# A change to a kernel

A Trainium2 kernel in Tile for eight cores. Each change is traced through the code before it is run; then its result is given, and at the end why.

## The inputs

From the reference program:

~~~python
kernel_name = 'mk_macaron_d1_jaxref_r8_a8f6b9'
_drawn_inputs = setup_float32
def setup_float32(seed: int=0):
    np.random.seed(seed)
    _w = jnp.asarray
    def _L0_attn_setup():
        import jax, jax.numpy as jnp
        import numpy as np
        B, L = (2, 512)
        D_MODEL, D_INNER, D_STATE, D_CONV, DT_RANK = (128, 256, 16, 4, 64)
        EPS = 1e-05
        key = jax.random.key(0)
        ks = jax.random.split(key, 8)
        s = lambda k, shape, scale=0.02: jax.random.normal(k, shape, jnp.float32) * scale
        A_init = jnp.tile(jnp.arange(1, D_STATE + 1, dtype=jnp.float32), (D_INNER, 1))
        return {'x': jax.random.normal(ks[0], (B, L, D_MODEL), jnp.float32), 'W_in': s(ks[1], (D_MODEL, 2 * D_INNER)), 'conv_w': s(ks[2], (D_INNER, D_CONV), 0.2), 'conv_b': jnp.zeros((D_INNER,), jnp.float32), 'W_x': s(ks[3], (D_INNER, DT_RANK + 2 * D_STATE)), 'W_dt': s(ks[4], (DT_RANK, D_INNER), 0.1), 'b_dt': jnp.full((D_INNER,), -4.6, jnp.float32), 'A_log': jnp.log(A_init), 'D_skip': jnp.ones((D_INNER,), jnp.float32), 'W_out': s(ks[5], (D_INNER, D_MODEL)), 'ln_g': jnp.ones((D_MODEL,), jnp.float32), 'ln_b': jnp.zeros((D_MODEL,), jnp.float32)}
    _L0_attn_in = _L0_attn_setup()
    def _L0_ffn_setup():
        import jax, jax.numpy as jnp
        import numpy as np
        B, S, DIM, FFN, E = (4, 256, 128, 512, 8)
        key = jax.random.key(0)
        k0, k1, k2, k3 = jax.random.split(key, 4)
        scale = 0.02
        return {'hidden_states': jax.random.normal(k0, (B, S, DIM), jnp.float32), 'router_w': jax.random.normal(k1, (DIM, E), jnp.float32) * scale, 'router_b': jnp.zeros((E,), jnp.float32), 'w1': jax.random.normal(k2, (E, DIM, 2 * FFN), jnp.float32) * scale, 'w2': jax.random.normal(k3, (E, FFN, DIM), jnp.float32) * scale}
    _L0_ffn_in = _L0_ffn_setup()
    _d = {'L0_attn_x': _L0_attn_in['x'], 'L0_attn_W_in': _L0_attn_in['W_in'], 'L0_attn_conv_w': _L0_attn_in['conv_w'], 'L0_attn_conv_b': _L0_attn_in['conv_b'], 'L0_attn_W_x': _L0_attn_in['W_x'], 'L0_attn_W_dt': _L0_attn_in['W_dt'], 'L0_attn_b_dt': _L0_attn_in['b_dt'], 'L0_attn_A_log': _L0_attn_in['A_log'], 'L0_attn_D_skip': _L0_attn_in['D_skip'], 'L0_attn_W_out': _L0_attn_in['W_out'], 'L0_attn_ln_g': _L0_attn_in['ln_g'], 'L0_attn_ln_b': _L0_attn_in['ln_b'], 'L0_ffn_router_w': _L0_ffn_in['router_w'], 'L0_ffn_router_b': _L0_ffn_in['router_b'], 'L0_ffn_w1': _L0_ffn_in['w1'], 'L0_ffn_w2': _L0_ffn_in['w2']}
    _x0 = _d['L0_attn_x']
    _d['L0_attn_x'] = jax.random.normal(jax.random.fold_in(jax.random.key(0), 1), (2, 1024, 128), dtype=_x0.dtype)
    del _x0
    return _d
def setup_float32(seed=0):
    import zlib
    import numpy as np
    out = dict(_drawn_inputs(seed))
    spreads = {'L0_attn_conv_b': (0.0, 0.1),
     'L0_attn_b_dt': (-4.599999904632568, 0.6),
     'L0_attn_D_skip': (1.0, 0.2),
     'L0_attn_ln_g': (1.0, 0.2),
     'L0_attn_ln_b': (0.0, 0.1),
     'L0_ffn_router_b': (0.0, 0.8)}
    factors = {'L0_attn_W_x': 8.0,
     'L0_attn_W_dt': 8.0,
     'L0_attn_A_log': 8.0,
     'L0_ffn_router_w': 8.0,
     'L0_ffn_w1': 8.0,
     'L0_ffn_w2': 8.0}
    for name, (base, spread) in spreads.items():
        noise = np.random.default_rng([zlib.crc32(name.encode()), seed]).standard_normal(out[name].shape)
        drawn = base * np.exp(spread * noise) if base else spread * noise
        out[name] = jnp.asarray(drawn.astype(out[name].dtype))
    for name, factor in factors.items():
        out[name] = (out[name] * factor).astype(out[name].dtype)
    return out
def setup_inputs():
    return {k: jnp.asarray(v).astype(jnp.bfloat16) for k, v in setup_float32(0).items()}
~~~

## The kernel

This version passes the check below. Lines that stand in the diff are not repeated here, as marked.

~~~python
import concourse.bass as bass
from concourse import mybir
from concourse.libnrt import (
    PhysicalAddress,
    get_dma_mask_from_physical,
    logical_to_physical_core_id,
)
from concourse.kernels.custom_comms.operand import DstId, remote_transfer
F32 = mybir.dt.float32
F16 = mybir.dt.float16
BF = mybir.dt.bfloat16
U32 = mybir.dt.uint32
I32 = mybir.dt.int32
ACTF = mybir.ActivationFunctionType
ALU = mybir.AluOpType
POOL = mybir.EngineType.Pool
PEE = mybir.EngineType.PE
P = 128
T = 256
NE = 8
S = 16
SH = 8
BL = 64
NOV = 3
NB = NE + NOV
SLOTS = NB * BL
NG = NE // 2 + NOV
# ... lines 28 to 33 stand in the diff
        "L0_attn_A_log": (("core_b", "hbm"), None),
    }
def phys_of(arm, rank):
    base = arm.logical - arm.logical % 8
    return logical_to_physical_core_id(base + rank, arm.node_id_4, trn_type="TRN2")
def engines(ps, pds, per):
    taken, out = 0, []
    for pd in pds:
        free = get_dma_mask_from_physical(ps, pd) & ~taken
        mine = [e for e in range(ENG) if free >> e & 1][:per]
        assert len(mine) == per
        m = sum(1 << e for e in mine)
        taken |= m
        out.append(m)
    return out
def send(tcc, arm, moves, sem, per):
    ps = arm.pa.phys
    pds = [phys_of(arm, r) for r, _, _ in moves]
    masks = engines(ps, pds, per)
    tr = []
    for (r, src, dst), pd, m in zip(moves, pds, masks):
        pa = PhysicalAddress.from_phys(pd)
        tr.append(
            remote_transfer(
                dst_ids=[DstId(rid=pa.rid, pnc=pa.pnc)],
                dma_engine_mask=m,
                remote_sem=sem.sem,
                src=src,
                dst=dst,
            )
        )
    tcc.remote_dma_fused(tr)
def kernel(tc, ins, outs):
    nc = tc.nc
    with (
# ... lines 69 to 75 stand in the diff
    V, A, G, PE, SP = nc.vector, nc.scalar, nc.gpsimd, nc.tensor, nc.sync
    full = lambda t: t[tuple(slice(None) for _ in t.shape)]
    g = lambda k: full(ins["L0_attn_" + k])
    r = lambda k: full(ins["L0_ffn_" + k])
    out = full(outs[0])
    def st(name, shape, dt=F16):
        return sb.tile(shape, dt, name=name)
    def psum(name):
        return tc.tile_pool(name=name, bufs=1, space=bass.MemoryType.PSUM)
# ... lines 85 to 97 stand in the diff
        SP.dma_start(out=w1[:, e:e + 2, :], in_=r("w1")[e:e + 2].rearrange("e p f -> p e f"))
    for e in range(0, NE, 2):
        SP.dma_start(out=w2[:, e:e + 2], in_=r("w2")[e:e + 2].rearrange("e (p k) d -> p e k d", k=4))
    w_in = st("w_in", [P, 512], BF)
    SP.dma_start(out=w_in[:], in_=g("W_in"))
    cw = st("cw", [P, 256, 4], BF)
    SP.dma_start(out=cw[:], in_=g("conv_w").partition_broadcast(P))
    w_x = st("w_x", [P, 2, 96], BF)
    SP.dma_start(out=w_x[:], in_=g("W_x").rearrange("(h p) c -> p h c", p=P))
    w_dt = st("w_dt", [64, 256], BF)
    SP.dma_start(out=w_dt[:], in_=g("W_dt"))
    a_log = st("a_log", [P, SH], BF)
    for hf in range(2):
        SP.dma_start(out=a_log[hf * 64:(hf + 1) * 64, :], in_=g("A_log")[:, hf * SH:(hf + 1) * SH])
    w_out = st("w_out", [P, 2, P], BF)
    SP.dma_start(out=w_out[:], in_=g("W_out").rearrange("(h p) c -> p h c", p=P))
    vecs = st("vecs", [2, 3, P], BF)
    for i, k in enumerate(("conv_b", "b_dt", "D_skip")):
        SP.dma_start(out=vecs[:, i, :], in_=g(k).rearrange("(h p) -> h p", p=P))
    ln_g = st("ln_g", [P, P], BF)
# ... lines 118 to 131 stand in the diff
    iota8 = st("iota8", [P, NE], U32)
    G.iota(iota8[:], pattern=[[1, NE]], base=0, channel_multiplier=0)
    e64 = st("e64", [P, 2, NE])
    G.iota(e64[:, 0, :], pattern=[[BL, NE]], base=0, channel_multiplier=0, **imprecise)
# ... lines 136 to 144 stand in the diff
    G.iota(iota3[:], pattern=[[1, NOV]], base=0, channel_multiplier=0, **imprecise)
# ... lines 146 to 153 stand in the diff
    halo = st("halo", [2, 2, 2, P])
    dtA = st("dtA", [P, 4, T], F32)
    UA = st("UA", [P, 4, 2, 64])
    BA = st("BA", [P, 4, 2, S])
# ... lines 158 to 208 stand in the diff
        mi = rot.tile([P, 2, 8], U32, name="mi")
        oh = rot.tile([P, 2, NE], F16, name="oh")
        for j in range(2):
            V.max(mx[:, j, :], lg[:, j, :])
        for j in range(2):
# ... lines 214 to 235 stand in the diff
        for tgt, base in ((cs, False), (cq, True)):
            for j in range(2):
                if base:
                    mm(tgt[:, j, :], ones16[:], e64[:, 0, :], True, False)
# ... lines 240 to 245 stand in the diff
        V.tensor_scalar(ov[:], cnt, (1.0 - 1e-3) / BL, RM, ALU.mult, ALU.add)
        V.tensor_tensor_scan(out=inc[:], data0=nrm8[:], data1=ov[:], initial=0.0, op0=ALU.add, op1=ALU.add)
        V.scalar_tensor_tensor(out=dd[:], in0=ov[:], scalar=float(-BL), in1=dconst[:], op0=ALU.mult, op1=ALU.add)
        V.scalar_tensor_tensor(out=dd[:], in0=inc[:], scalar=float(BL), in1=dd[:], op0=ALU.mult, op1=ALU.add)
        gq = rot.tile([P, 2, NE], F32, name="gq")
        V.scalar_tensor_tensor(out=gq[:], in0=cs, scalar=float(BL), in1=dd[:].unsqueeze(1).to_broadcast([P, 2, NE]),
                               op0=ALU.is_ge, op1=ALU.mult)
        V.tensor_tensor(out=gq[:], in0=cq, in1=gq[:], op=ALU.add)
        V.tensor_tensor(out=gq[:], in0=gq[:], in1=oh[:], op=ALU.mult)
# ... lines 255 to 262 stand in the diff
        ef = rot.tile([1, NOV], F32, name="ef")
# ... lines 264 to 290 stand in the diff
            else:
                w = w1[:, bass.ds(ev[b - NE], 1), half * 512:(half + 1) * 512].rearrange("p a f -> p (a f)")
            return w.rearrange("p (m k) -> p k m", k=4)[:, k, :]
        def w2_of(b, k):
            if b < NE:
                return w2[:, b, k, :]
            return w2[:, bass.ds(ev[b - NE], 1), k, :].rearrange("p a d -> p (a d)")
        hh = rot.tile([P, NB, 4, BL], F16, name="hh", bufs=1)
        def up(step):
            qs = [bank(), bank()]
            n = len(step) * 256
            for half in range(2):
                for i, b in enumerate(step):
                    for k in range(4):
                        c = (4 * i + k) * BL
                        yield lambda c=c, b=b, half=half, k=k: mm(
                            qs[half][:, c:c + BL], w1_of(b, half, k), xs[:, b * BL:(b + 1) * BL])
            def evac():
                sa = rot.tile([P, 512], F16, name="sa")
                A.activation(sa[:, 0:n], qs[0][:, 0:n], ACTF.Silu)
# ... lines 311 to 316 stand in the diff
                f()
        def mix(main, side, every):
            n = 0
            for f in main:
                f()
                n += 1
                if n % every == 0:
                    f2 = next(side, None)
                    if f2 is not None:
                        f2()
        def chain(*steps):
            for s_ in steps:
# ... lines 329 to 362 stand in the diff
        def bb():
# ... lines 364 to 384 stand in the diff
        for arm in tc.SwitchCoreId([POOL], n=256):
# ... lines 386 to 398 stand in the diff
                mm(pc[:, h * 512 + sft:h * 512 + T], Wk[:, k, h * P:(h + 1) * P], xT[:, 0:T - sft], k == 3, False)
        hT = st("hT", [P, 4])
        ph = acc()
# ... lines 402 to 413 stand in the diff
            A.activation(xc[:, h, :], pc[:, h * 512:h * 512 + T], ACTF.Silu, bias=cols[:, 0, h:h + 1])
        A.activation(sz[:].rearrange("p a b -> p (a b)"), pz[:, 0:512], ACTF.Silu)
        A.preload_act_table_set(LNEXP)
        pd = acc()
        for h in range(2):
            mm(pd[0:96, 0:T], w_x[:, h, :], xc[:, h, :], h == 0, h == 1)
        dbl = st("dbl", [96, T])
        V.tensor_copy(dbl[:], pd[0:96, 0:T])
        pB = acc()
        for j in range(2):
            for h in range(2):
                mm(pB[:, j * S:(j + 1) * S], xc[:, h, j * P:(j + 1) * P], w_x[:, h, 64:80], h == 0, h == 1)
        BT = st("BT", [P, 2, S])
        V.tensor_copy(BT[:].rearrange("p a b -> p (a b)"), pB[:, 0:2 * S])
        for arm in tc.SwitchCoreId([POOL], n=256):
            rank = arm.logical % 8
            q, die = rank % 4, rank & 4
# ... lines 431 to 437 stand in the diff
        lx = st("lx", [P, 2, T], F32)
# ... lines 439 to 476 stand in the diff
            rank = arm.logical % 8
            q, die = rank % 4, rank & 4
            for hf in range(2):
                send(tcc, arm, [(die + p, dt[(p % 2) * 64:(p % 2) * 64 + 64, p // 2, :],
                                 dtA[hf * 64:hf * 64 + 64, q, :]) for p in range(4)], s_dt, 4)
        make_bd(1, 0)
        for arm in tc.SwitchCoreId([POOL], n=256):
            rank = arm.logical % 8
            q, die = rank % 4, rank & 4
            send(tcc, arm, [(die + p, UT[:, p].rearrange("p j c -> p (j c)"), UA[:, q].rearrange("p j c -> p (j c)"))
# ... lines 487 to 535 stand in the diff
            send(tcc, arm, [(die + p, ys[:, p, :], Y[(q % 2) * 64:(q % 2) * 64 + 64, q // 2, :]) for p in range(4)], s_y, 4)
# ... lines 537 to 551 stand in the diff
                                   op0=ALU.subtract, op1=ALU.mult)
        for j in range(2):
# ... lines 554 to 561 stand in the diff
    xlo = st("xlo", [P, 2, P])
    with tc.collective(replica_groups=[list(range(8))], sems=7,
                       shared_outs=[halo[:], dtA[:], UA[:], BA[:], CA[:], Y[:], fin[:]]) as tcc:
        s_halo, s_dt, s_u, s_b, s_c, s_y, s_fin = tcc.sems
        ffn([x_sb], lambda j: x_sb[:, j, :], lambda j: x_sb[:, j, :], lambda j: x1[:, j, :], "1", BF)
# ... lines 567 to 573 stand in the diff
                send(tcc, arm, [(0, x3[:].rearrange("p a b -> p (a b)"), fin[:, rank].rearrange("p a b -> p (a b)"))], s_fin, 8)
            else:
                tcc.wait_inc(s_fin, 7 * 8, acquire=[fin[:]])
        of = out.rearrange("b (c p j) d -> p (b c) (j d)", c=4, p=P)
        SP.dma_start(out=of[:, 0], in_=x3[:].rearrange("p j d -> p (j d)"))
        SP.dma_start(out=of[:, 1:4], in_=fin[:, 1:4].rearrange("p q j d -> p q (j d)"))
        A.dma_start(out=of[:, 4:8], in_=fin[:, 4:8].rearrange("p q j d -> p q (j d)"))
~~~

## The check

Each version is built for the chip and then run in the instruction-level simulator with its race detector on. The run must end, and the outputs must be finite and agree with the reference within bounds. A version can fail by a data race, a semaphore race, a deadlock, NaN or inf, wrong values, a read of memory that it has not written, or a refusal by the build. The simulator fills memory that was never written with NaN and refuses most reads of bytes that still belong to an earlier tile. Tile gives a tile its slot at its first write; tiles of one tag take their slots in the order in which the code first writes them, while other ready work may be reordered; a deadlock over slots is found when the kernel is built.

## Change 1, to the kernel above

~~~diff
--- before.py
+++ after.py
@@ -28,6 +28,7 @@
 ENG = 16
 RM = 12582912.0
 ACTE = mybir.EngineType.Activation
+DVEE = mybir.EngineType.DVE
 def input_shard_spec():
     return {
         "L0_attn_x": ("core_a", ("core_b", "hbm"), None),
@@ -69,7 +70,7 @@
         tc.tile_pool(name="sb", bufs=1) as sb,
         tc.tile_pool(name="rot", bufs=3) as rot,
         tc.tile_pool(name="dr", bufs=1, space=bass.MemoryType.DRAM) as dr,
-        tc.manual_schedule(engines={ACTE, POOL}),
+        tc.manual_schedule(engines={ACTE, POOL, PEE, DVEE}),
     ):
         build(tc, nc, ins, outs, sb, rot, dr)
 def build(tc, nc, ins, outs, sb, rot, dr):
@@ -85,13 +86,13 @@
     def mm(o, l, x, a=True, z=True):
         PE.matmul(o, lhsT=l, rhs=x, start=a, stop=z)
     LNEXP = "natural_log_exp_and_others"
-    A.preload_act_table_set(LNEXP)
     x_sb = st("x_sb", [P, 2, P], BF)
     SP.dma_start(out=x_sb[:], in_=g("x")[0].rearrange("(p j) d -> p j d", j=2))
     rw = st("rw", [P, NE], BF)
     A.dma_start(out=rw[:], in_=r("router_w"))
     rb = st("rb", [P, NE], BF)
     A.dma_start(out=rb[:], in_=r("router_b").partition_broadcast(P))
+    A.preload_act_table_set(LNEXP)
     w1 = st("w1", [P, NE, 1024], BF)
     w2 = st("w2", [P, NE, 4, P], BF)
     for e in range(0, NE, 2):
@@ -118,14 +119,21 @@
     SP.dma_start(out=ln_g[:], in_=g("ln_g").partition_broadcast(P))
     ln_b = st("ln_b", [P, P], BF)
     SP.dma_start(out=ln_b[:], in_=g("ln_b").partition_broadcast(P))
+    imprecise = dict(allow_small_or_imprecise_dtypes=True)
     ones16 = st("ones16", [P, P])
     V.memset(ones16[:], 1.0)
+    fill = st("fill", [P, 256])
+    V.memset(fill[:], 0.0)
     eps = st("eps", [P, 1], F32)
     V.memset(eps[:], 1e-5)
-    imprecise = dict(allow_small_or_imprecise_dtypes=True)
+    nrm8 = st("nrm8", [P, NE], F32)
+    V.memset(nrm8[:], -RM)
     id16 = st("id16", [P, P])
     G.affine_select(out=id16[:], in_=ones16[:], pattern=[[-1, P]], compare_op=ALU.is_equal,
                     fill=0.0, base=0, channel_multiplier=1)
+    dconst = st("dconst", [P, NE], F32)
+    G.iota(dconst[:], pattern=[[-BL, NE]], base=NE * BL - BL, channel_multiplier=0, **imprecise)
+    V.tensor_scalar(dconst[:], dconst[:], BL * RM, None, ALU.add)
     U16 = st("U16", [P, P])
     G.affine_select(out=U16[:], in_=ones16[:], pattern=[[1, P]], compare_op=ALU.is_gt,
                     fill=0.0, base=0, channel_multiplier=-1)
@@ -136,9 +144,6 @@
     G.memset(e64[:, 1, :], -BL / 2)
     G.affine_select(out=e64[:], in_=e64[:], pattern=[[0, 2], [0, NE]], compare_op=ALU.is_equal,
                     fill=0.0, base=0, channel_multiplier=1)
-    dconst = st("dconst", [P, NE], F32)
-    G.iota(dconst[:], pattern=[[-BL, NE]], base=NE * BL - BL, channel_multiplier=0, **imprecise)
-    V.tensor_scalar(dconst[:], dconst[:], BL * RM, None, ALU.add)
     iotaS = st("iotaS", [P, SLOTS])
     G.iota(iotaS[:], pattern=[[1, SLOTS]], base=0, channel_multiplier=0, **imprecise)
     iota3 = st("iota3", [1, NOV], F32)
@@ -146,8 +151,6 @@
     slotp = st("slotp", [P, NG], F32)
     G.iota(slotp[:, 0:4], pattern=[[P, 4]], base=0, channel_multiplier=1, **imprecise)
     G.iota(slotp[:, 4:NG], pattern=[[BL, NOV]], base=NE * BL, channel_multiplier=1, **imprecise)
-    nrm8 = st("nrm8", [P, NE], F32)
-    V.memset(nrm8[:], -RM)
     ysb = st("ysb", [P, NG, P])
     V.memset(ysb[:, 4:NG, :], 0.0)
     rcs = st("rcs", [P, 1, NE], F32)
@@ -158,51 +161,64 @@
     CA = dr.tile([S, 4, T], F16, name="CA")
     Y = st("Y", [P, 2, T])
     fin = st("fin", [P, 8, 2, P], BF)
+    V.memset(halo[:], 0.0)
     V.memset(fin[:], 0.0)
-    V.memset(halo[:], 0.0)
-    def stats(src, tag, sd=False):
-        stt = rot.tile([P, 2, 6], F32, name="st" + tag)
-        mv = rot.tile([P, 2, 2], F32, name="mv" + tag)
-        for j in range(2):
-            V.bn_stats(stt[:, j, :], src(j))
-        for j in range(2):
-            V.bn_aggr(mv[:, j, :], stt[:, j, :])
+    def warm(us, tile_):
+        for _ in range(int(us * 3.5)):
+            mm(tile_[:, 0:256], ones16[:], fill[:])
+    def rstd(mv, tag, sd=False):
         rs = rot.tile([P, 2, 2], F32, name="rs" + tag)
         A.activation(rs[:, 0, :], mv[:, :, 1], ACTF.Ln, bias=eps[:])
         if sd:
             A.activation(rs[:, 1, :], rs[:, 0, :], ACTF.Exp, scale=0.5)
         A.activation(rs[:, 0, :], rs[:, 0, :], ACTF.Exp, scale=-0.5)
-        return mv, rs[:, 0, :], rs[:, 1, :]
-    def ffn(*args):
+        return rs[:, 0, :], rs[:, 1, :]
+    def stats(src, tag, mid=(None, None)):
+        sb_ = rot.tile([P, 2, 6], F32, name="st" + tag)
+        mv = rot.tile([P, 2, 2], F32, name="mv" + tag)
+        for j in range(2):
+            V.bn_stats(sb_[:, j, :], src(j))
+            if mid[j]:
+                mid[j]()
+        for j in range(2):
+            V.bn_aggr(mv[:, j, :], sb_[:, j, :])
+        return mv
+    def ffn(*args, **kw):
         with psum("psf") as ps:
-            ffn_body(ps, *args)
-    def ffn_body(ps, parts, src, res, dst, tag, xdt):
+            ffn_body(ps, *args, **kw)
+    def ffn_body(ps, parts, src, res, dst, tag, xdt, mid=(None, None)):
         def bank():
             return ps.tile([P, 512], F32, name="q" + tag, bufs=6)
         def acc():
             return ps.tile([P, 512], F32, name="acc" + tag, bufs=2)
-        if tag == "1":
+        first = tag == "1"
+        np_ = len(parts)
+        xT = rot.tile([P, np_, T], xdt, name="xT" + tag, bufs=1)
+        pts = [bank() for _ in parts]
+        warm(1.6 if first else 1.4, pts[0])
+        if first:
             pr = acc()
             mm(pr[:, 0:NE], ones16[:], rw[:])
-            V.tensor_copy(rcs[:, 0, :], pr[:, 0:NE])
-        xT = rot.tile([P, len(parts), T], xdt, name="xT" + tag, bufs=1)
-        mv, rs, sd = stats(src, "f", True)
-        for i, part in enumerate(parts):
-            pt = bank()
+        mv = stats(src, "f", mid)
+        for part, pt in zip(parts, pts):
             for j in range(2):
                 mm(pt[:, j * P:(j + 1) * P], part[:, j, :], id16[:])
-            (V.tensor_copy if i == len(parts) - 1 else A.copy)(xT[:, i, :], pt[:, 0:T])
+        for i in range(np_ - 1):
+            A.copy(xT[:, i, :], pts[i][:, 0:T])
+        rs, sd = rstd(mv, "f", True)
+        if first:
+            V.tensor_copy(rcs[:, 0, :], pr[:, 0:NE])
         kk = rot.tile([P, 2, NE], F32, name="kk")
         kb = rot.tile([P, 2, NE], F32, name="kb")
         V.tensor_tensor(out=kk[:], in0=rcs[:].to_broadcast([P, 2, NE]), in1=mv[:, :, 0:1].to_broadcast([P, 2, NE]), op=ALU.mult)
+        V.tensor_copy(xT[:, np_ - 1, :], pts[-1][:, 0:T])
         V.tensor_tensor(out=kb[:], in0=rb[:].unsqueeze(1).to_broadcast([P, 2, NE]), in1=sd.unsqueeze(2).to_broadcast([P, 2, NE]), op=ALU.mult)
         V.tensor_tensor(out=kk[:], in0=kb[:], in1=kk[:], op=ALU.subtract)
-        nmr = rot.tile([P, 2], F32, name="nmr")
-        V.scalar_tensor_tensor(out=nmr[:], in0=mv[:, :, 0], scalar=-1.0, in1=rs, op0=ALU.mult, op1=ALU.mult)
         pl = acc()
-        for j in range(2):
-            for i in range(len(parts)):
-                mm(pl[:, j * NE:(j + 1) * NE], xT[:, i, j * P:(j + 1) * P], rw[:], i == 0, i == len(parts) - 1)
+        warm(0.3, pl)
+        for j in range(2):
+            for i in range(np_):
+                mm(pl[:, j * NE:(j + 1) * NE], xT[:, i, j * P:(j + 1) * P], rw[:], i == 0, i == np_ - 1)
         lg = rot.tile([P, 2, NE], F32, name="lg")
         V.tensor_tensor(out=lg[:], in0=pl[:, 0:2 * NE].rearrange("p (j e) -> p j e", j=2), in1=kk[:], op=ALU.add)
         mx = rot.tile([P, 2, 8], F32, name="mx")
@@ -214,22 +230,11 @@
             V.max_index(mi[:, j, :], mx[:, j, :], lg[:, j, :])
         V.tensor_tensor(out=oh[:], in0=iota8[:].unsqueeze(1).to_broadcast([P, 2, NE]),
                         in1=mi[:, :, 0:1].to_broadcast([P, 2, NE]), op=ALU.is_equal)
-        xn = rot.tile([P, 2, P], F16, name="xn")
-        for j in range(2):
-            A.activation(xn[:, j, :], src(j), ACTF.Identity, bias=nmr[:, j:j + 1], scale=rs[:, j:j + 1])
-        nmx = rot.tile([P, 2], F32, name="nmx")
-        ex = rot.tile([P, 2, NE], F32, name="ex")
-        sm = rot.tile([P, 2], F32, name="sm")
-        mp = rot.tile([P, 2], F32, name="mp")
-        G.tensor_tensor(out=nmx[:], in0=mx[:, :, 0], in1=rs, op=ALU.mult)
-        G.tensor_scalar(nmx[:], nmx[:], -1.0, None, ALU.mult)
-        for j in range(2):
-            A.activation(ex[:, j, :], lg[:, j, :], ACTF.Exp, bias=nmx[:, j:j + 1], scale=rs[:, j:j + 1], accum_out=sm[:, j:j + 1])
-        A.preload_act_table_set("silu_and_others")
         pk = acc()
         cs = pk[:, 0:2 * NE].rearrange("p (j e) -> p j e", j=2)
         cq = pk[:, 2 * NE:4 * NE].rearrange("p (j e) -> p j e", j=2)
         cnt = pk[:, 4 * NE:5 * NE]
+        warm(0.8, pk)
         mm(cnt, ones16[:], e64[:, 1, :], True, False)
         mm(cnt, ones16[:], oh[:, 0, :], False, False)
         mm(cnt, ones16[:], oh[:, 1, :], False, True)
@@ -240,6 +245,19 @@
                 if j:
                     mm(tgt[:, j, :], ones16[:], oh[:, 0, :], not base, False)
                 mm(tgt[:, j, :], U16[:], oh[:, j, :], not base and not j, True)
+        nmr = rot.tile([P, 2], F32, name="nmr")
+        nmx = rot.tile([P, 2], F32, name="nmx")
+        V.scalar_tensor_tensor(out=nmr[:], in0=mv[:, :, 0], scalar=-1.0, in1=rs, op0=ALU.mult, op1=ALU.mult)
+        V.scalar_tensor_tensor(out=nmx[:], in0=mx[:, :, 0], scalar=-1.0, in1=rs, op0=ALU.mult, op1=ALU.mult)
+        xn = rot.tile([P, 2, P], F16, name="xn")
+        for j in range(2):
+            A.activation(xn[:, j, :], src(j), ACTF.Identity, bias=nmr[:, j:j + 1], scale=rs[:, j:j + 1])
+        ex = rot.tile([P, 2, NE], F32, name="ex")
+        sm = rot.tile([P, 2], F32, name="sm")
+        mp = rot.tile([P, 2], F32, name="mp")
+        for j in range(2):
+            A.activation(ex[:, j, :], lg[:, j, :], ACTF.Exp, bias=nmx[:, j:j + 1], scale=rs[:, j:j + 1], accum_out=sm[:, j:j + 1])
+        A.preload_act_table_set("silu_and_others")
         ov = rot.tile([P, NE], F32, name="ov")
         inc = rot.tile([P, NE], F32, name="inc")
         dd = rot.tile([P, NE], F32, name="dd")
@@ -255,8 +273,20 @@
         pos = rot.tile([P, 2], F32, name="pos")
         V.reduce_sum(pos[:], gq[:], axis=mybir.AxisListType.X)
         OH = rot.tile([P, 2, SLOTS], F16, name="OH", bufs=1)
-        for j in range(2):
-            V.tensor_scalar(OH[:, j, :], iotaS[:], pos[:, j:j + 1], None, ALU.is_equal)
+        cuts = ((0, 256), (256, SLOTS))
+        for lo, hi in cuts:
+            for j in range(2):
+                V.tensor_scalar(OH[:, j, lo:hi], iotaS[:, lo:hi], pos[:, j:j + 1], None, ALU.is_equal)
+        p16 = rot.tile([P, 2], F16, name="p16")
+        A.copy(p16[:], pos[:])
+        xs = rot.tile([P, SLOTS], F16, name="xs", bufs=1)
+        ga, gb = bank(), bank()
+        warm(1.3, ga)
+        for gx, (lo, hi) in zip((ga, gb), cuts):
+            for j in range(2):
+                mm(gx[:, 0:hi - lo], xn[:, j, :], OH[:, j, lo:hi], j == 0, j == 1)
+        V.tensor_copy(xs[:, 0:256], ga[:, 0:256])
+        A.copy(xs[:, 256:], gb[:, 0:SLOTS - 256])
         eq = rot.tile([1, NOV, NE], F32, name="eq")
         V.tensor_tensor(out=eq[:], in0=inc[0:1, :].unsqueeze(1).to_broadcast([1, NOV, NE]),
                         in1=iota3[:].unsqueeze(2).to_broadcast([1, NOV, NE]), op=ALU.is_le)
@@ -264,27 +294,18 @@
         V.reduce_sum(ef[:], eq[:], axis=mybir.AxisListType.X)
         ei = rot.tile([1, NOV], I32, name="ei")
         V.tensor_scalar(ei[:], ef[:], float(NE - 1), None, ALU.min)
-        xs = rot.tile([P, SLOTS], F16, name="xs", bufs=1)
-        HS = SLOTS // 2
-        ga, gb = bank(), bank()
-        for gx, lo in ((ga, 0), (gb, HS)):
-            for j in range(2):
-                mm(gx[:, 0:HS], xn[:, j, :], OH[:, j, lo:lo + HS], j == 0, j == 1)
-        V.tensor_copy(xs[:, 0:HS], ga[:, 0:HS])
-        A.copy(xs[:, HS:], gb[:, 0:HS])
-        p16 = rot.tile([P, 2], F16, name="p16")
-        V.tensor_copy(p16[:], pos[:])
+        V.reciprocal(mp[:], sm[:])
+        V.tensor_scalar(mp[:], mp[:], 0.5, None, ALU.mult)
         ppb = acc()
         for j in range(2):
             mm(ppb[:, j * P:(j + 1) * P], p16[:, j:j + 1].to_broadcast([P, P]), id16[:])
         posb = rot.tile([P, T], F16, name="posb")
         A.copy(posb[:], ppb[:, 0:T])
         OT = rot.tile([P, NG, T], F16, name="OT", bufs=1)
-        for q in range(NG):
+        for q in range(4):
             G.tensor_scalar(OT[:, q, :], posb[:], slotp[:, q:q + 1], None, ALU.is_equal)
-        _, ev = nc.values_load_multi_w_load_instructions(
-            ei[:], engines=[PEE], min_val=0, max_val=NE - 1,
-            skip_runtime_bounds_check_because="clamped to 0..7 above")
+        ot_left = [4, 5, 6]
+        ev = []
         def w1_of(b, half, k):
             if b < NE:
                 w = w1[:, b, half * 512:(half + 1) * 512]
@@ -311,6 +332,9 @@
                 b0 = step[0]
                 V.tensor_tensor(out=hh[:, b0:b0 + len(step)].rearrange("p b k t -> p (b k t)"), in0=qs[1][:, 0:n],
                                 in1=sa[:, 0:n], op=ALU.mult)
+                if ot_left:
+                    q = ot_left.pop(0)
+                    V.tensor_scalar(OT[:, q, :], posb[:], slotp[:, q:q + 1], None, ALU.is_equal)
             yield evac
         def run(gen):
             for f in gen:
@@ -329,34 +353,37 @@
                 yield from up(s_)
         side = chain((8, 9), (10,))
         run(up((0, 1)))
+        _, vals = nc.values_load_multi_w_load_instructions(
+            ei[:], engines=[PEE], min_val=0, max_val=NE - 1,
+            skip_runtime_bounds_check_because="clamped to 0..7 above")
+        ev.extend(vals)
         for s_ in ((2, 3), (4, 5), (6, 7)):
             mix(up(s_), side, 2)
         run(side)
         A.preload_act_table_set(LNEXP)
-        yb = [acc(), acc()]
+        ya, yd_, yc = acc(), acc(), bank()
         def down(blocks):
             for b in blocks:
                 if b < 6:
-                    o = yb[0][BL * (b % 2):BL * (b % 2) + BL, b // 2 * P:b // 2 * P + P]
+                    o = ya[BL * (b % 2):BL * (b % 2) + BL, b // 2 * P:b // 2 * P + P]
                 elif b < NE:
-                    o = yb[1][BL * (b % 2):BL * (b % 2) + BL, 0:P]
+                    o = yc[BL * (b % 2):BL * (b % 2) + BL, 0:P]
                 else:
-                    o = yb[1][0:BL, (b - NE + 1) * P:(b - NE + 2) * P]
+                    o = yd_[0:BL, (b - NE) * P:(b - NE + 1) * P]
                 for k in range(4):
                     yield lambda b=b, k=k, o=o: mm(o, hh[:, b, k, :], w2_of(b, k), k == 0, k == 3)
         side = down((8, 9, 10))
-        mix(down(range(8)), side, 2)
+        run(down((0, 1, 2, 3)))
+        mix(down((4, 5)), side, 2)
+        mix(down((6, 7)), side, 2)
         run(side)
-        V.tensor_copy(ysb[:, 0:3, :].rearrange("p a b -> p (a b)"), yb[0][:, 0:384])
-        A.copy(ysb[:, 3, :], yb[1][:, 0:P])
-        A.copy(ysb[0:BL, 4:NG, :].rearrange("p a b -> p (a b)"), yb[1][0:BL, P:(NOV + 1) * P])
-        V.reciprocal(mp[:], sm[:])
-        V.tensor_scalar(mp[:], mp[:], 0.5, None, ALU.mult)
+        V.tensor_copy(ysb[:, 0:3, :].rearrange("p a b -> p (a b)"), ya[:, 0:384])
+        V.tensor_copy(ysb[:, 3, :], yc[:, 0:P])
+        A.copy(ysb[0:BL, 4:NG, :].rearrange("p a b -> p (a b)"), yd_[0:BL, 0:NOV * P])
         py = [bank(), bank()]
         for j in range(2):
             for q in range(NG):
                 mm(py[j][:, 0:P], OT[:, q, j * P:(j + 1) * P], ysb[:, q, :], q == 0, q == NG - 1)
-        for j in range(2):
             V.scalar_tensor_tensor(out=dst(j), in0=py[j][:, 0:P], scalar=mp[:, j:j + 1], in1=res(j),
                                    op0=ALU.mult, op1=ALU.add)
     def mixer(ps):
@@ -364,21 +391,21 @@
             return ps.tile([P, 1024], F32, name="bb", bufs=3)
         def acc():
             return ps.tile([P, 512], F32, name="acc", bufs=2)
-        Wk = st("Wk", [P, 4, 256])
-        for k in range(4):
-            G.tensor_tensor(out=Wk[:, k, :], in0=w_in[:, 0:256], in1=cw[:, :, k], op=ALU.mult)
         pv = acc()
         for i in range(3):
             mm(pv[:, 2 * i:2 * i + 2], vecs[:, i, :], id16[0:2, 0:2])
         cols = st("cols", [P, 3, 2], F32)
-        V.tensor_copy(cols[:].rearrange("p a b -> p (a b)"), pv[:, 0:6])
+        Wk = st("Wk", [P, 4, 256])
+        for k in (3, 2, 1, 0):
+            G.tensor_tensor(out=Wk[:, k, :], in0=w_in[:, 0:256], in1=cw[:, :, k], op=ALU.mult)
         I2 = st("I2", [P, 64])
         G.tensor_tensor(out=I2[:], in0=id16[:, 0:64], in1=id16[:, 64:128], op=ALU.add)
         Aneg = st("Aneg", [P, SH], F32)
+        xn2 = st("xn2", [P, 2, P])
+        mvb = stats(lambda j: x1[:, j, :], "b")
+        V.tensor_copy(cols[:].rearrange("p a b -> p (a b)"), pv[:, 0:6])
+        rsb, _ = rstd(mvb, "b")
         A.activation(Aneg[:], a_log[:], ACTF.Exp)
-        G.tensor_scalar(Aneg[:], Aneg[:], -1.0, None, ALU.mult)
-        xn2 = st("xn2", [P, 2, P])
-        mvb, rsb, _ = stats(lambda j: x1[:, j, :], "b")
         A.preload_act_table_set("silu_and_others")
         for j in (1, 0):
             V.tensor_scalar(xn2[:, j, :], x1[:, j, :], mvb[:, j, 0:1], rsb[:, j:j + 1], ALU.subtract, ALU.mult)
@@ -386,13 +413,19 @@
             rank = arm.logical % 8
             slot = 0 if (rank % 4) != 3 else 1
             send(tcc, arm, [((rank & 4) + ((rank + 1) & 3), xn2[P - 2:P, :, :], halo[:, slot, :, :])], s_halo, 8)
+        G.tensor_scalar(Aneg[:], Aneg[:], -1.0, None, ALU.mult)
         tcc.wait_inc(s_halo, 8, acquire=[halo[:]])
+        x1b = st("x1b", [P, 2, P], F32)
+        for j in range(2):
+            G.tensor_tensor(out=x1b[:, j, :], in0=x1[:, j, :], in1=ln_b[:], op=ALU.add)
         pt = bb()
-        for j in range(2):
+        warm(1.8, pt)
+        for j in (1, 0):
             mm(pt[:, j:T:2], xn2[:, j, :], id16[:])
         xT = st("xT", [P, T])
         V.tensor_copy(xT[:], pt[:, 0:T])
         pc = bb()
+        warm(0.4, pc)
         for h in range(2):
             for k in (3, 2, 1, 0):
                 sft = 3 - k
@@ -402,12 +435,12 @@
         for j in range(2):
             mm(ph[:, j:4:2], halo[:, 0, j, :], id16[0:2, 0:2])
         V.tensor_copy(hT[:], ph[:, 0:4])
+        pz = bb()
+        for h in range(2):
+            mm(pz[:, h * T:(h + 1) * T], w_in[:, 256 + h * P:256 + (h + 1) * P], xT[:])
         for h in range(2):
             for k in range(3):
                 mm(pc[:, h * 512:h * 512 + 3 - k], Wk[:, k, h * P:(h + 1) * P], hT[:, k + 1:4], False, k == 2)
-        pz = bb()
-        for h in range(2):
-            mm(pz[:, h * T:(h + 1) * T], w_in[:, 256 + h * P:256 + (h + 1) * P], xT[:])
         xc = st("xc", [P, 2, T])
         sz = st("sz", [P, 2, T])
         for h in range(2):
@@ -431,7 +464,9 @@
             send(tcc, arm, [(die + p, BT[:].rearrange("p j c -> p (j c)"), BA[:, q].rearrange("p j c -> p (j c)"))
                             for p in range(4)], s_b, 4)
             send(tcc, arm, [(die + p, dbl[80:96, :], CA[:, q, :]) for p in range(4)], s_c, 4)
+        tcc.wait_inc(s_b, 16, acquire=[BA[:]])
         pdt = bb()
+        warm(0.2, pdt)
         for h in range(2):
             mm(pdt[:, h * 512:h * 512 + T], w_dt[:, h * P:(h + 1) * P], dbl[0:64, :])
         xm = st("xm", [P, 2, T], F32)
@@ -439,38 +474,36 @@
         dt = st("dt", [P, 2, T], F32)
         u = st("u", [P, 2, T])
         UT = st("UT", [P, 4, 2, 64])
-        pu = bb()
-        puv = pu[:, 0:512].rearrange("p (q j c) -> p q j c", q=4, j=2)
+        pu = [acc(), acc()]
+        warm(1.5, pu[0])
         for h in range(2):
             V.tensor_scalar(xm[:, h, :], pdt[:, h * 512:h * 512 + T], cols[:, 1, h:h + 1], 30.0, ALU.add, ALU.min)
         for h in range(2):
             A.activation(lx[:, h, :], xm[:, h, :], ACTF.Exp)
             A.activation(lx[:, h, :], lx[:, h, :], ACTF.Ln, bias=1.0)
+        yd = st("yd", [P, 2, T])
+        def skip(h):
+            V.scalar_tensor_tensor(out=yd[:, h, :], in0=xc[:, h, :], scalar=cols[:, 2, h:h + 1], in1=sz[:, h, :],
+                                   op0=ALU.mult, op1=ALU.mult)
+        skip(0)
         for h in range(2):
             V.scalar_tensor_tensor(out=dt[:, h, :], in0=pdt[:, h * 512:h * 512 + T], scalar=cols[:, 1, h:h + 1],
                                    in1=lx[:, h, :], op0=ALU.add, op1=ALU.max)
-        for h in range(2):
             V.tensor_tensor(out=u[:, h, :], in0=dt[:, h, :], in1=xc[:, h, :], op=ALU.mult)
+        for h in range(2):
+            puv = pu[h][:, 0:256].rearrange("p (q j c) -> p q j c", q=2, j=2)
             for j in range(2):
-                mm(puv[:, 2 * h:2 * h + 2, j, :], u[:, h, j * P:(j + 1) * P], id16[:])
-            (V.tensor_copy if h else A.copy)(UT[:, 2 * h:2 * h + 2], puv[:, 2 * h:2 * h + 2])
-        tcc.wait_inc(s_b, 16, acquire=[BA[:]])
-        tcc.wait_inc(s_c, 16, acquire=[CA[:]])
-        Cb = st("Cb", [P, SH, 4 * T])
-        for sl in range(SH):
-            for hf in range(2):
-                SP.dma_start(out=Cb[hf * 64:(hf + 1) * 64, sl, :],
-                             in_=CA[sl + SH * hf, :, :].rearrange("q t -> (q t)").partition_broadcast(64))
+                mm(puv[:, :, j, :], u[:, h, j * P:(j + 1) * P], id16[:])
+            (V.tensor_copy if h else A.copy)(UT[:, 2 * h:2 * h + 2], puv)
+        skip(1)
         B8 = BA[:].rearrange("p q j c -> p (q j) c")
         U8 = UA[:].rearrange("p q j c -> p (q j) c")
-        Bds = []
+        Bds = [st(f"Bd{sl}", [P, 8, 2, P]) for sl in range(SH)]
         def make_bd(sl, c):
             G.affine_select(out=Bds[sl][:, 4 * c:4 * c + 4],
                             in_=B8[:, 4 * c:4 * c + 4, sl:sl + SH + 1:SH].unsqueeze(3).to_broadcast([P, 4, 2, P]),
                             pattern=[[0, 4], [0, 2], [-1, P]], compare_op=ALU.is_equal, fill=0.0, base=0,
                             channel_multiplier=1)
-        for sl in range(SH):
-            Bds.append(st(f"Bd{sl}", [P, 8, 2, P]))
         make_bd(0, 0)
         make_bd(0, 1)
         for arm in tc.SwitchCoreId([POOL], n=256):
@@ -487,49 +520,86 @@
                             for p in range(4)], s_u, 4)
         tcc.wait_inc(s_dt, 32, acquire=[dtA[:]])
         tcc.wait_inc(s_u, 16, acquire=[UA[:]])
+        tcc.wait_inc(s_c, 16, acquire=[CA[:]])
         make_bd(1, 1)
         for sl in range(2, SH):
             make_bd(sl, 0)
             make_bd(sl, 1)
-        yd = st("yd", [P, 2, T])
-        for h in range(2):
-            V.scalar_tensor_tensor(out=yd[:, h, :], in0=xc[:, h, :], scalar=cols[:, 2, h:h + 1], in1=sz[:, h, :],
-                                   op0=ALU.mult, op1=ALU.mult)
-        x1b = st("x1b", [P, 2, P], F32)
-        for j in range(2):
-            G.tensor_tensor(out=x1b[:, j, :], in0=x1[:, j, :], in1=ln_b[:], op=ALU.add)
+        Cb = st("Cb", [P, SH, 4 * T])
+        for sl in range(SH):
+            for hf in range(2):
+                SP.dma_start(out=Cb[hf * 64:(hf + 1) * 64, sl, :],
+                             in_=CA[sl + SH * hf, :, :].rearrange("q t -> (q t)").partition_broadcast(64))
         dtf = dtA[:].rearrange("p q t -> p (q t)")
-        yacc = [acc(), acc()]
-        hCs = []
+        ys = st("ys", [64, 4, T])
+        pbs, dAs, hss, hCs = {}, {}, {}, {}
+        on_pool = (2, 3, 4)
+        LAST = SH - 1
+        def feed(sl):
+            pbs[sl] = bb()
+            if sl == 0:
+                warm(1.0, pbs[0])
+            for i in range(8):
+                for hf in range(2):
+                    mm(pbs[sl][hf * 64:(hf + 1) * 64, i * P:(i + 1) * P], U8[:, i, :], Bds[sl][:, i, hf, :])
+        def decay(sl):
+            dAs[sl] = rot.tile([P, 4 * T], F16, name="dA")
+            A.activation(dAs[sl][:], dtf, ACTF.Exp, scale=Aneg[:, sl:sl + 1])
+        def scan(sl, a, z):
+            if a == 0:
+                hss[sl] = rot.tile([P, 4 * T], F16, name="hs", bufs=7)
+                hCs[sl] = rot.tile([P, 4 * T], F16, name="hC", bufs=7)
+            V.tensor_tensor_scan(out=hss[sl][:, a:z], data0=dAs[sl][:, a:z], data1=pbs[sl][:, a:z],
+                                 initial=0.0 if a == 0 else hss[sl][:, a - 1:a], op0=ALU.mult, op1=ALU.add)
+        def times_c(sl, a, z):
+            (G if sl in on_pool else V).tensor_tensor(out=hCs[sl][:, a:z], in0=hss[sl][:, a:z], in1=Cb[:, sl, a:z], op=ALU.mult)
         def ysum(sl):
-            cuts = [(0, 512), (512, 1024)] if sl < SH - 1 else [(0, 512), (512, 768), (768, 1024)]
+            cuts = [(0, 512), (512, 1024)] if sl < LAST else [(0, 512), (512, 768), (768, 1024)]
             for a, z in cuts:
                 c = a // 512
-                mm(yacc[c][0:64, a - 512 * c:z - 512 * c], I2[:], hCs[sl][:, a:z], sl == 0, sl == SH - 1 and z % 512 == 0)
-        ys = st("ys", [64, 4, T])
-        for sl in range(SH):
-            last = sl == SH - 1
-            pb = bb()
-            for i in range(8):
-                for hf in range(2):
-                    mm(pb[hf * 64:(hf + 1) * 64, i * P:(i + 1) * P], U8[:, i, :], Bds[sl][:, i, hf, :])
-            dA = rot.tile([P, 4 * T], F16, name="dA")
-            A.activation(dA[:], dtf, ACTF.Exp, scale=Aneg[:, sl:sl + 1])
-            hs = rot.tile([P, 4 * T], F16, name="hs", bufs=7)
-            hC = rot.tile([P, 4 * T], F16, name="hC", bufs=7)
-            pieces = [(0, 1024)] if not last else [(0, 768), (768, 1024)]
-            for a, z in pieces:
-                V.tensor_tensor_scan(out=hs[:, a:z], data0=dA[:, a:z], data1=pb[:, a:z],
-                                     initial=0.0 if a == 0 else hs[:, a - 1:a], op0=ALU.mult, op1=ALU.add)
-                (G if sl in (1, 2, 3, 4, 5) else V).tensor_tensor(out=hC[:, a:z], in0=hs[:, a:z], in1=Cb[:, sl, a:z], op=ALU.mult)
-            hCs.append(hC)
-            if sl >= 2:
-                ysum(sl - 2)
-        for s2 in (6, 7):
-            ysum(s2)
+                mm(yacc[c][0:64, a - 512 * c:z - 512 * c], I2[:], hCs[sl][:, a:z], sl == 0, sl == LAST and z % 512 == 0)
+        for sl in range(3):
+            feed(sl)
+            decay(sl)
+        yacc = [acc(), acc()]
+        scan(0, 0, 1024)
+        feed(3)
+        decay(3)
+        scan(1, 0, 1024)
+        feed(4)
+        decay(4)
+        times_c(0, 0, 1024)
+        ysum(0)
+        scan(2, 0, 1024)
+        feed(5)
+        decay(5)
+        times_c(1, 0, 1024)
+        ysum(1)
+        times_c(2, 0, 1024)
+        scan(3, 0, 1024)
+        feed(6)
+        decay(6)
+        times_c(3, 0, 1024)
+        scan(4, 0, 1024)
+        feed(7)
+        decay(7)
+        times_c(4, 0, 1024)
+        ysum(2)
+        scan(5, 0, 1024)
+        scan(6, 0, 1024)
+        times_c(5, 0, 1024)
+        ysum(3)
+        ysum(5)
+        scan(7, 0, 768)
+        times_c(6, 0, 1024)
+        ysum(4)
+        ysum(6)
+        times_c(7, 0, 768)
+        scan(7, 768, 1024)
+        times_c(7, 768, 1024)
+        ysum(7)
         A.copy(ys[:, 0:2, :].rearrange("p a b -> p (a b)"), yacc[0][0:64, :])
-        A.copy(ys[:, 2, :], yacc[1][0:64, 0:T])
-        V.tensor_copy(ys[:, 3, :], yacc[1][0:64, T:2 * T])
+        V.tensor_copy(ys[:, 2:4, :].rearrange("p a b -> p (a b)"), yacc[1][0:64, :])
         for arm in tc.SwitchCoreId([POOL], n=256):
             rank = arm.logical % 8
             q, die = rank % 4, rank & 4
@@ -537,15 +607,17 @@
         tcc.wait_inc(s_y, 16, acquire=[Y[:]])
         yg = st("yg", [P, 2, T])
         po = bb()
+        warm(1.6, po)
         for j in range(2):
             for h in range(2):
                 mm(po[:, j * 512:j * 512 + P], yd[:, h, j:T:2], w_out[:, h, :], h == 0, False)
         for h in range(2):
             V.tensor_tensor(out=yg[:, h, :], in0=Y[:, h, :], in1=sz[:, h, :], op=ALU.mult)
-        for j in range(2):
-            for h in range(2):
+        for h in range(2):
+            for j in range(2):
                 mm(po[:, j * 512:j * 512 + P], yg[:, h, j:T:2], w_out[:, h, :], False, h == 1)
-        mvc, rsc, _ = stats(lambda j: po[:, j * 512:j * 512 + P], "c")
+        mvc = stats(lambda j: po[:, j * 512:j * 512 + P], "c")
+        rsc, _ = rstd(mvc, "c")
         an = st("an", [P, 2, P], F32)
         for j in range(2):
             V.scalar_tensor_tensor(out=an[:, j, :], in0=po[:, j * 512:j * 512 + P], scalar=mvc[:, j, 0:1], in1=ln_g[:],
@@ -554,8 +626,8 @@
             V.scalar_tensor_tensor(out=x2[:, j, :], in0=an[:, j, :], scalar=rsc[:, j:j + 1], in1=x1b[:, j, :],
                                    op0=ALU.mult, op1=ALU.add)
             A.copy(xhi[:, j, :], x2[:, j, :])
-        for j in range(2):
-            V.tensor_tensor(out=xlo[:, j, :], in0=x2[:, j, :], in1=xhi[:, j, :], op=ALU.subtract)
+    def split(j):
+        V.tensor_tensor(out=xlo[:, j, :], in0=x2[:, j, :], in1=xhi[:, j, :], op=ALU.subtract)
     x1 = st("x1", [P, 2, P], F32)
     x2 = st("x2", [P, 2, P], F32)
     xhi = st("xhi", [P, 2, P], BF)
@@ -567,7 +639,8 @@
         with psum("psm") as ps:
             mixer(ps)
         x3 = st("x3", [P, 2, P], BF)
-        ffn([xhi, xlo], lambda j: x2[:, j, :], lambda j: x2[:, j, :], lambda j: x3[:, j, :], "2", F16)
+        ffn([xhi, xlo], lambda j: x2[:, j, :], lambda j: x2[:, j, :], lambda j: x3[:, j, :], "2", F16,
+            mid=(lambda: split(0), lambda: split(1)))
         for arm in tc.SwitchCoreId([POOL], n=256):
             rank = arm.logical % 8
             if rank:
~~~

### Trace

1. Hunks in order.
- DVEE is added; `manual_schedule` now covers ACT, Pool, PE and DVE, so those four follow code order.
- The first table preload moves behind two ACT DMA starts.
- `fill` (F16, [P,256], 512 bytes per partition) is new; `nrm8`, `dconst`, `imprecise` move up; the `halo` and `fin` memsets swap.
- `warm` is new; `stats` is split into `stats` and `rstd`, with a `mid` hook.
- FFN: `pts` are allocated early, `pr`'s copy moves, `nmr`/`nmx` go to DVE behind the counts, `xs` is cut at 256, `p16` moves to ACT, OT slices 4..6 to DVE, the register load moves behind the first `up`, and the outputs split into `ya`, `yd_`, `yc`.
- Mixer: constants are reordered, `pu` uses tag `acc`, the `s_b` wait moves up and the `s_c` wait down, `yd` and `x1b` move up, and the scan loop is unrolled by hand.
- `split` leaves the mixer and becomes ffn 2's `mid`.

2. New names. `imprecise` now precedes the `dconst` iota. `fill` is written by `V.memset(fill[:], 0.0)` before any `warm`. DVE's `dconst` `tensor_scalar` waits on Pool's iota, and Pool before it needs only `ones16`, which DVE sets first. No cycle. `rs[:, 1, :]` stays unwritten where `sd` is false, but those callers bind it to `_`.

3. Does `warm` damage a group? Trips are `int(us * 3.5)`: 1.6 gives 5, 1.4 gives 4, 0.3 gives 1, 0.8 gives 2, 0.2 gives 0. Each is a start-and-stop matmul of a 128-column stationary operand with 256 columns, one bank. Later groups open with start: `cnt` has `True, False`, `pc` has `k == 3`, `po` has `h == 0`. By the PSUM page of the Trainium skill, `first_mm` clears a whole bank's bits on the quadrants that the matmul writes and overwrites, so stale zeros are not added. In `pk` the groups run one after another (`cnt`, `cs`, `cq`), none resumed after another start. Every `warm` is issued before the real groups of its tile.

4. FFN acc slots (2). ffn 1 order of first writes: `pr`, `pl`, `pk`, `ppb`, `ya`, `yd_`. `pk`'s warm needs `pr` freed by `V.tensor_copy(rcs...)`, which waits on nothing later on PE. `ppb` needs `pl` freed by the `lg` add. `ya` needs `pk` freed by DVE's reads of `cs`, `cq`, `cnt`; `yd_` needs `ppb` freed by ACT's `posb` copy. All those readers stand earlier in the code than the next writer.

5. FFN bank slots (6), ffn 1. `pts` 0, `ga` 1, `gb` 2, step (0,1) 3 and 4. In the first mix, (2,3) q0 takes 5, side (8,9) q0 takes the slot of `pts` after main trip 2, and (2,3) q1 takes that of `ga` at trip 9. A two-block step yields 16 matmuls and an evac, so the side has done 8 by trip 16. Second mix: (4,5) q0 takes the slot of `gb`; side q1 at trip 2 and (4,5) q1 at trip 9 need the banks of (0,1), whose evac was issued already. Third mix: (6,7) q0 takes a bank of (2,3), side evac at trip 2, block 10 q0 at trip 4, (6,7) q1 at trip 9, block 10 q1 at trip 12. At most six are live and each reuse waits on a copy or an evac earlier in code. Could such an evac wait on a later PE instruction? ACT reaches it through `p16`, `xs`, `posb`; DVE through the `xs` copy, `ei` and `mp`. All their PE sources precede `run(up((0, 1)))`. ffn 2 adds one `pts` bank, freed equally early.

6. Are `ev` values present before use? `w1_of` touches `ev` only for b >= 8, inside lambdas run by `mix`, after `ev.extend(vals)`. `ei` is written on DVE before the first evac; nothing loops back.

7. Is OT complete? Pool writes q = 0..3; `ot_left = [4, 5, 6]` is emptied by the evacs of (0,1), (2,3) and (4,5); six evacs occur. NG = 4 + 3 = 7. The `py` matmuls come after all of them. Each DVE slice has one SBUF tensor plus a pointer scalar on the same partitions.

8. Cut shapes. SLOTS = 704; `ga` holds 256 columns, `gb` 448, each within 512. `xs[:, 256:]` has 448 columns, matching `SLOTS - 256`.

9. Outputs. Blocks 0..5 fill `ya` columns 0:384 on halves 0 and 64; 6 and 7 fill `yc[:, 0:P]`; 8..10 fill `yd_[0:64, 0:384]`. The copies read exactly those. Interleaving is only across banks: main with `yd_`, whose blocks run serially.

10. Mixer `bb` (3 slots of two banks) and `acc` (2): exactly eight banks. `bb` order is `pt`, `pc`, `pz`, `pdt`, `pbs[0]`... `pdt` follows `pt`'s copy into `xT`; `pbs[0..2]` take what `xc`, `sz` and the `dt` operations free. `feed(3)` needs scan 0 done, and DVE's scan 0 needs only `feed(0)` and `decay(0)`. `acc`: `pv`, `ph`, `pd`, `pB`, `pu[0]`, `pu[1]`, `yacc`; `yacc` needs the two UT copies, long before.

11. The scan order, as queues. DVE: s0, s1, c0, s2, c1, s3, s4, s5, s6, c5, s7a, c6, c7a, s7b, c7b. PE: f0 f1 f2 f3 f4 y0 f5 y1 f6 f7 y2 y3 y5 y4 y6 y7. `feed(5)` needs s2; y0, ahead of it, needs c0, which precedes s2. f6 needs s3, behind c1, and y1 needs c1. f7 needs s4. Pool does c2, c3, c4 after all `make_bd`. `dA` (3): decay 3 needs s0, decay 7 needs s4. `hs[7]` reuses `hs[0]`, read last by c0; `hC[7]` needs y0. Every arrow points backwards. Start is only `sl == 0`, issued first; the sum order 5 before 4 leaves the total alike. s7b takes `hss[7][:, 767:768]`, written by s7a.

12. Waits. `s_b`: 4 senders times 4 is 16, waited after this core's `s_b` and `s_c` sends; every core sends before waiting. The `make_bd` reads of BA follow. `wait_inc(s_c, 16, acquire=[CA[:]])` now stands after the `s_dt` and `s_u` waits, and the `Cb` DMA reads of CA are emitted after it, so the order survives. Their first consumer c0 comes later in code. `s_halo` keeps its count and wait.

13. Remaining moves. `yd` is written once per half by `skip`; `xc`, `sz`, `cols` exist by then. The `pu` view has q=2, j=2, c=64 over 256 columns, and each matmul writes 128 of them. `Aneg` is exponentiated on ACT before the silu preload and negated on Pool before `decay`. `x1b` is built before `x2`. `split(j)` reads `x2` and `xhi` after ACT's copy, and `xlo` precedes its transpose on PE.

14. Table sets: Ln and Exp run under LNEXP in `rstd`, `ex` and `Aneg`; Silu only after its preload; the switch back precedes `lx` and the next `rstd`. `yacc[1]` is now copied whole by DVE, `yacc[0]` by ACT, separate banks.

15. No fault survives. The main danger is a slot cycle now that PE and DVE are fixed in order; the riskiest access is `feed(sl)` reusing a `bb` slot, closed by each `scan` that frees it standing earlier, with no PE need beyond earlier feeds and sums. Second is CA's later acquire, closed by `Cb` following the wait. Whole-kernel order on unseen lines leaves a small doubt. The forecast is that the version should pass.

Verdict before the run: it passes the check (chance of passing: 87 in 100).

### Result

The version passed the check.

## Why change 1 passed

A near version read memory that it had not written, or went out of bounds:

~~~text
concourse.bass_interp.WorkerFailure: Worker process crashed during simulation: 1 (exit code 1), 2 (exit code 1), 3 (exit code 1), 4 (exit code 1)
Worker 1 raised RuntimeError: Attempt to read data for sbuf tensor xlo_185 (id: 43) accessed memory that's uninitialized
(The other workers' errors are in this exception's `raised`, and on stderr.)
~~~

From that version to this one:

~~~diff
--- before.py
+++ after.py
@@ -200,4 +200,5 @@
             pr = acc()
             mm(pr[:, 0:NE], ones16[:], rw[:])
+        mv = stats(src, "f", mid)
         for part, pt in zip(parts, pts):
             for j in range(2):
@@ -205,5 +206,4 @@
         for i in range(np_ - 1):
             A.copy(xT[:, i, :], pts[i][:, 0:T])
-        mv = stats(src, "f", mid)
         rs, sd = rstd(mv, "f", True)
         if first:
~~~

The place that could most easily have broken is the residue `xlo` of ffn 2. The change takes its writes out of the mixer's end and puts them in `split(j)`, which now runs only when `stats` calls `mid[j]()`. PE reads `xlo` in `mm(pt[:, j * P:(j + 1) * P], part[:, j, :], id16[:])`, since ffn 2's parts are `[xhi, xlo]`.

The line that keeps it right is `mv = stats(src, "f", mid)`, standing before `for part, pt in zip(parts, pts):`. Both halves of `xlo` are then written in the code before the transposes read them, and Tile orders PE behind DVE.

The near version differs only in having that call after the transposes and the `A.copy` loop. There the matmul is met before any write of `xlo`, so no earlier write exists for it to wait on, and the later write cannot help. Its message names this: a read of "sbuf tensor xlo_185" that is "uninitialized".

The rule comes from the message and from Tile's tracking of accesses in traced order: a read depends on writes already traced. ffn 1, with `mid=(None, None)`, does not depend on the position in this way.

On a chip. No chip run of this version is shown, and a pass in the simulator leaves that open.

The trace in hindsight. The forecast was right. Step 13 decided it with "`xlo` precedes its transpose on PE", though it did not quote the `stats` call that makes this true, and step 15 ranked slot reuse as the larger risk.

Step 6 is false in "inside lambdas run by `mix`". The third mix makes 17 main trips and so 8 side calls: the evac of (8,9) and seven of block 10's eight matmuls. The eighth is run by `run(side)`, still after `ev.extend(vals)`. Step 1 is false for `nmr` in "`nmr`/`nmx` go to DVE": the removed line for `nmr` was already a `V.scalar_tensor_tensor`, and only `nmx` came over from Pool.

The pass settles, at the build, the doubt over slot cycles and, for the simulator, that over the later CA acquire. Step 15's doubt over unseen lines closed with it.

To carry over. When a tile's write is moved into a callback, find the call that runs it and check that the call stands in the code before the first instruction that reads the tile.
